# A change to a kernel

A Trainium2 kernel in Tile. Each change is traced through the code before it is run; then its result is given, and at the end why.

## The inputs

From the reference program:

~~~python
kernel_name = 'mk_cond_resid_d1_seqx_r4_d36b50'
def setup_inputs(seed: int=0):
    np.random.seed(seed)
    _w = jnp.asarray
    def _rec_inputs():
        import jax
        import jax.numpy as jnp
        _rk = jax.random.key(seed)
        x = -0.0005207 + 1.001 * jax.random.normal(jax.random.fold_in(_rk, 1), (8, 512, 256), jnp.float32)
        _lenS = 512 - jax.random.randint(jax.random.fold_in(_rk, 7), (8,), 0, max(1, 512 // 4) + 1, jnp.int32)
        _lenS2 = 512 - jax.random.randint(jax.random.fold_in(_rk, 8), (8,), 0, max(1, 512 // 4) + 1, jnp.int32)
        fside_Bx8_0 = jax.random.uniform(jax.random.fold_in(_rk, 11), (8, 8), jnp.float32, 0.0, 0.556406)
        condB_sharedgateprob = jax.random.uniform(jax.random.fold_in(_rk, 12), (8,), jnp.float32, 0.0, 0.794948)
        return (x, fside_Bx8_0, condB_sharedgateprob)
    x, fside_Bx8_0, condB_sharedgateprob = _rec_inputs()
    def _L0_cond_setup():
        import jax, jax.numpy as jnp
        import numpy as np
        E, B, S, D, F = (8, 2, 256, 256, 1024)
        key = jax.random.key(seed)
        ks = jax.random.split(key, 9)
        sc_d = 1.0 / np.sqrt(D)
        sc_f = 1.0 / np.sqrt(F)
        hidden_states = jax.random.normal(ks[0], (B, S, D), dtype=jnp.float32)
        gating_probs = jax.nn.softmax(jax.random.normal(ks[1], (B, E), dtype=jnp.float32), axis=-1)
        shared_gate_prob = jax.nn.sigmoid(jax.random.normal(ks[2], (B, 1), dtype=jnp.float32))
        Wg = jax.random.normal(ks[3], (E, D, F), dtype=jnp.float32) * sc_d
        Wu = jax.random.normal(ks[4], (E, D, F), dtype=jnp.float32) * sc_d
        Wd = jax.random.normal(ks[5], (E, F, D), dtype=jnp.float32) * sc_f
        Sg = jax.random.normal(ks[6], (D, F), dtype=jnp.float32) * sc_d
        Su = jax.random.normal(ks[7], (D, F), dtype=jnp.float32) * sc_d
        Sd = jax.random.normal(ks[8], (F, D), dtype=jnp.float32) * sc_f
        return {'hidden_states': hidden_states, 'gating_probs': gating_probs, 'shared_gate_prob': shared_gate_prob, 'Wg': Wg, 'Wu': Wu, 'Wd': Wd, 'Sg': Sg, 'Su': Su, 'Sd': Sd}
    _L0_cond_all = _L0_cond_setup()
    _L0_cond_in = {k: v for k, v in _L0_cond_all.items() if k in ('Wg', 'Wu', 'Wd', 'Sg', 'Su', 'Sd')}
    del _L0_cond_all
    return {'x': x, 'fside_Bx8_0': fside_Bx8_0, 'condB_sharedgateprob': condB_sharedgateprob, 'L0_cond_Wg': _L0_cond_in['Wg'], 'L0_cond_Wu': _L0_cond_in['Wu'], 'L0_cond_Wd': _L0_cond_in['Wd'], 'L0_cond_Sg': _L0_cond_in['Sg'], 'L0_cond_Su': _L0_cond_in['Su'], 'L0_cond_Sd': _L0_cond_in['Sd']}
~~~

## The kernel

This version passes the check below.

~~~python
from contextlib import ExitStack
import concourse.bass as bass
import concourse.tile as tile
from concourse import mybir
from concourse.bass import ts
from concourse.masks import make_identity
from concourse._compat import with_exitstack
F32 = mybir.dt.float32
AF = mybir.ActivationFunctionType
ALU = mybir.AluOpType
PSUM = bass.MemoryType.PSUM
@with_exitstack
def kernel_body(
    ctx: ExitStack,
    tc: tile.TileContext,
    x: bass.AP,
    gates: bass.AP,
    shared_gate: bass.AP,
    Wg: bass.AP,
    Wu: bass.AP,
    Wd: bass.AP,
    Sg: bass.AP,
    Su: bass.AP,
    Sd: bass.AP,
    out: bass.AP,
):
    nc = tc.nc
    B, S, D = x.shape
    E, _, F = Wg.shape
    P = 128
    NT = S // P
    NE = E + 1
    NI = 4
    GRP = F // (NI * P)
    NH = B // NI
    CI = (0.0, 1.0, -1.0, 2.0)
    PAIRS = ((1, 0), (0, 2), (3, 0), (1, 2), (3, 1), (3, 2))
    OWN = (0, 1, 2, 3)
    const = ctx.enter_context(tc.tile_pool(name="const", bufs=1))
    wpool = ctx.enter_context(tc.tile_pool(name="w", bufs=5))
    atpool = ctx.enter_context(tc.tile_pool(name="at", bufs=3))
    upool = ctx.enter_context(tc.tile_pool(name="u", bufs=3))
    xpool = ctx.enter_context(tc.tile_pool(name="xp", bufs=4))
    vpool = ctx.enter_context(tc.tile_pool(name="v", bufs=3))
    bpool = ctx.enter_context(tc.tile_pool(name="b", bufs=2))
    ppool = ctx.enter_context(tc.tile_pool(name="p", bufs=6))
    ddpool = ctx.enter_context(tc.tile_pool(name="dd", bufs=8))
    hpool = ctx.enter_context(tc.tile_pool(name="h", bufs=11))
    sumpool = ctx.enter_context(tc.tile_pool(name="sum", bufs=8))
    tpool = ctx.enter_context(tc.tile_pool(name="t", bufs=2))
    apool = ctx.enter_context(tc.tile_pool(name="ap", bufs=1))
    zpool = ctx.enter_context(tc.tile_pool(name="z", bufs=6))
    spool = ctx.enter_context(tc.tile_pool(name="s", bufs=4))
    dpool = ctx.enter_context(tc.tile_pool(name="d", bufs=2))
    iopool = ctx.enter_context(tc.tile_pool(name="io", bufs=2))
    dram = ctx.enter_context(
        tc.tile_pool(name="dram", bufs=1, space=bass.MemoryType.DRAM)
    )
    ps_g = ctx.enter_context(tc.tile_pool(name="ps_g", bufs=3, space=PSUM))
    ps_o = ctx.enter_context(tc.tile_pool(name="ps_o", bufs=1, space=PSUM))
    ident = const.tile([P, P], F32, name="ident")
    make_identity(nc, ident)
    gp = nc.gpsimd
    ve = nc.vector
    def weights(e):
        return (Wg[e], Wu[e], Wd[e]) if e < E else (Sg, Su, Sd)
    coef = const.tile([P, NE, B], F32, name="coef")
    gt = const.tile([P, B, E], F32, name="gt")
    sgt = const.tile([P, B], F32, name="sgt")
    def load_gates():
        nc.scalar.dma_start(
            gt.rearrange("p b e -> p (b e)"),
            gates.rearrange("b e -> (b e)").partition_broadcast(P),
        )
        nc.scalar.dma_start(sgt, shared_gate.partition_broadcast(P))
    def make_coef():
        rest = const.tile([P, B], F32, name="rest")
        gp.tensor_scalar(rest, sgt, -1.0, 1.0, ALU.mult, ALU.add)
        for e in range(E):
            gp.tensor_tensor(coef[:, e, :], gt[:, :, e], rest, ALU.mult)
        gp.tensor_copy(coef[:, E, :], sgt)
    scratch = {}
    outgoing = []
    xhub = {}
    xdram = {}
    turned = [False, False]
    po_next = [0]
    held = [False, False]
    def new_po(name, turns=False):
        k = po_next[0]
        if held[k]:
            k = 1 - k
        if not turns:
            po_next[0] = 1 - k
        return ps_o.tile([P, S], F32, tag=f"po{k}", name=name), k
    def load_rows(pool, tag, b):
        rows = []
        for c in range(2):
            t = pool.tile([P, 2, D], F32, tag=tag, name=f"xin{b}_{c}")
            nc.sync.dma_start(
                t, x[b].rearrange("(p t) d -> p t d", t=NT)[:, 2 * c : 2 * c + 2, :]
            )
            rows.append(t)
        return rows
    def load_turned(to, b):
        at = x[b].rearrange("(c r t) d -> r t c d", r=32, t=NT)
        for k in (1, 0):
            for q in range(4):
                nc.sync.dma_start(
                    to[k][ts(q, 32)].rearrange("r (t c d) -> r t c d", t=NT, d=32),
                    at[:, :, :, ts(4 * k + q, 32)],
                )
    def first_products(u, rows):
        xt = xhub[0, 0] = xpool.tile([P, 2, S], F32, tag="x", name="x0_0")
        banks = []
        for k in range(2):
            pt, n = new_po(f"ptx0_0_{k}")
            turned[n] = True
            banks.append(pt)
        for m in range(2):
            u.bank[0, 0, m] = new_bank(u, m, "c00")
        def half(t, c):
            return t.rearrange("d (l t h) -> d l t h", l=4, h=32)[:, :, 2 * c : 2 * c + 2]
        def bring(c, k):
            at = banks[k].rearrange("d (l t h) -> d t h l", l=4, h=32)
            for t in range(2):
                nc.tensor.transpose(at[:, 2 * c + t], rows[c][:, t, ts(k, P)], ident)
            (nc.scalar.copy if k else ve.tensor_copy)(half(xt[:, k], c), half(banks[k], c))
        def product(c, m):
            nc.tensor.matmul(
                half(u.bank[0, 0, m], c), u.raw[0][:, m, 0], half(xt[:, 0], c),
                start=c == 0, stop=True, skip_group_check=True,
            )
        bring(0, 0)
        bring(0, 1)
        product(0, 0)
        bring(1, 0)
        product(0, 1)
        bring(1, 1)
        product(1, 0)
        product(1, 1)
    def turn_x(h, rows):
        for i in range(1, NI):
            xt = xpool.tile([P, 2, S], F32, tag="x", name=f"x{h}_{i}")
            for n_, k in enumerate((1, 0)):
                pt, n = new_po(f"ptx{h}_{i}_{k}")
                at = pt.rearrange("d (l t h) -> d t h l", l=4, h=32)
                for t in range(NT):
                    nc.tensor.transpose(at[:, t], rows[i][t // 2][:, t % 2, ts(k, P)], ident)
                turned[n] = True
                if k == 1:
                    nc.scalar.copy(xt[:, 1], pt)
                else:
                    ve.scalar_tensor_tensor(
                        xt[:, 0], xt[:, 1], -CI[i], pt, ALU.mult, ALU.add
                    )
                if n_ == 1:
                    xhub[h, i] = xt
                yield
    def prepare(h):
        def tile_of(name):
            return iopool.tile([P, 2, S], F32, tag="io", name=f"{name}{h}")
        for i in range(NI):
            to = xdram[h, i] = dram.tile([P, 2, S], F32, tag=f"xd{h}_{i}", name=f"xd{h}_{i}")
            rows = [
                zpool.tile([P, S], F32, tag="z", name=f"xin{i}_{k}_{h}") for k in range(2)
            ]
            load_turned(rows, NI * h + i)
            yield
            yield
            both = tile_of(f"xt{i}_")
            for k in (1, 0):
                ve.transpose(both[:, k], rows[k])
                if k == 0 and CI[i] != 0.0:
                    ve.scalar_tensor_tensor(
                        both[:, 0], both[:, 1], -CI[i], both[:, 0], ALU.mult, ALU.add
                    )
                yield
            yield
            for k in (1, 0):
                nc.sync.dma_start(to[:, k], both[:, k])
            yield
        for p, (i, j) in enumerate(PAIRS):
            d = CI[i] - CI[j]
            to = dram.tile([P, 3, S], F32, tag=f"xs{h}_{p}", name=f"xs{h}_{p}")
            at = {}
            for n in (i, j):
                at[n] = tile_of(f"f{p}_{n}_")
                nc.sync.dma_start(at[n], xdram[h, n])
            yield
            yield
            v, B_i, B_j = at[i][:, 0], at[i][:, 1], at[j][:, 1]
            gp.tensor_tensor(v, v, at[j][:, 0], ALU.subtract)
            if d != 1.0:
                gp.tensor_scalar(v, v, 1.0 / d, 0.0, ALU.mult, ALU.add)
            yield
            gp.tensor_tensor(B_j, v, B_j, ALU.add)
            yield
            gp.tensor_tensor(B_i, v, B_i, ALU.add)
            yield
            yield
            yield
            for k, made in enumerate((v, B_j, B_i)):
                nc.sync.dma_start(to[:, k], made)
            scratch[h, p] = to
            yield
    def load_x(h, i):
        xhub[h, i] = xpool.tile([P, 2, S], F32, tag="x", name=f"x{h}_{i}")
        nc.sync.dma_start(xhub[h, i], xdram[h, i])
    def x_difference(u, p):
        i, j = PAIRS[p]
        if u.n == 0 and p in (3, 4):
            v = iopool.tile([P, 2, S], F32, tag="io", name=f"v{u.name}_{p}")[:, 0]
        else:
            v = vpool.tile([P, S], F32, tag="v", name=f"v{u.name}_{p}")
        if (u.h, p) not in scratch:
            d = CI[i] - CI[j]
            ve.tensor_sub(v, xhub[u.h, i][:, 0], xhub[u.h, j][:, 0])
            if d != 1.0:
                nc.scalar.mul(v, v, 1.0 / d)
        else:
            nc.sync.dma_start(v, scratch[u.h, p][:, 0])
        u.V[p] = v
    def x_sums(u, p):
        i, j = PAIRS[p]
        v = u.V[p]
        b = bpool.tile([P, 2, S], F32, tag="b", name=f"b{u.name}_{p}")
        if (u.h, p) not in scratch:
            ve.tensor_add(b[:, 0], v, xhub[u.h, j][:, 1])
            gp.tensor_tensor(b[:, 1], v, xhub[u.h, i][:, 1], ALU.add)
            scratch[u.h, p] = dram.tile(
                [P, 3, S], F32, tag=f"xs{u.h}_{p}", name=f"xs{u.h}_{p}"
            )
            u.store.append((scratch[u.h, p], v, b))
        else:
            nc.sync.dma_start(b, scratch[u.h, p][:, 1:3])
        u.VB[p] = b
    def store_forms(u):
        for to, v, b in u.store:
            nc.sync.dma_start(to[:, 0], v)
            nc.sync.dma_start(to[:, 1:3], b)
        u.store = []
    def touch_banks():
        banks = [
            pool.tile([P, S], F32, tag=tag, name=f"touch{tag}{k}")
            for pool, tag, n in ((ps_g, "g0", 3), (ps_g, "g1", 3), (ps_o, "po0", 1), (ps_o, "po1", 1))
            for k in range(n)
        ]
        zero = zpool.tile([P, 2 * S], mybir.dt.bfloat16, tag="z", name="zero")[:, :S]
        ve.memset(zero, 0.0)
        warm = const.tile([P, 1], F32, name="warm")
        nc.scalar.activation(warm, ident[:, 0:1], AF.Silu)
        for bank in banks:
            nc.tensor.matmul(bank, zero[:, 0:P], zero, start=True, stop=True)
    class Unit:
        pass
    units = []
    for h in range(NH):
        for e in range(NE):
            for g in range(GRP):
                u = Unit()
                u.n, u.h, u.e, u.g = len(units), h, e, g
                u.opens = e == 0 and g == 0
                u.closes = e == NE - 1 and g == GRP - 1
                u.name = f"{h}_{e}_{g}"
                u.raw, u.at, u.U, u.W, u.V, u.VB = {}, {}, {}, {}, {}, {}
                u.Ps, u.Ds, u.f, u.bank, u.h_ = {}, {}, {}, {}, {}
                u.sg, u.rows, u.cols, u.X, u.store = {}, {}, {}, {}, []
                u.sums = []
                u.ad, u.Ud, u.Wd = {}, {}, {}
                units.append(u)
    def load_w(u, i, queue=nc.sync):
        if i not in u.raw:
            u.raw[i] = wpool.tile([P, 2, 2, P], F32, tag="w", name=f"w{u.name}_{i}")
        t = u.raw[i]
        for m in range(2):
            queue.dma_start(
                t[:, m],
                weights(u.e)[m][:, ts(NI * u.g + i, P)].rearrange(
                    "(k p) f -> p k f", p=P
                ),
            )
    def make_at(u, i):
        raw = u.raw[i]
        if CI[i] == 0.0:
            u.at[i] = raw[:, :, 1]
            return
        t = atpool.tile([P, 2, P], F32, tag="at", name=f"at{u.name}_{i}")
        at_of(t, CI[i], raw[:, :, 0], raw[:, :, 1])
        u.at[i] = t
    def at_of(t, c, a, A):
        if c == -1.0:
            gp.tensor_tensor(t, A, a, ALU.subtract)
        else:
            gp.tensor_tensor(t, a, A, ALU.add)
            if c == 2.0:
                gp.tensor_tensor(t, t, a, ALU.add)
    def w_difference(u, p):
        i, j = PAIRS[p]
        U = upool.tile([P, 2, P], F32, tag="u", name=f"u{u.name}_{p}")
        gp.tensor_tensor(U, u.at[i], u.at[j], ALU.subtract)
        u.U[p] = U
    def w_sums(u, p):
        i, j = PAIRS[p]
        d = CI[i] - CI[j]
        W = bpool.tile([P, 2, 2, P], F32, tag="wb", name=f"wb{u.name}_{p}")
        a = [u.raw[k][:, :, 0] for k in (i, j)]
        if d != 1.0:
            for r in range(2):
                nc.scalar.mul(W[:, r], a[r], d)
                a[r] = W[:, r]
        gp.tensor_tensor(W[:, 0], u.U[p], a[0], ALU.subtract)
        gp.tensor_tensor(W[:, 1], a[1], u.U[p], ALU.subtract)
        u.W[p] = W
    def load_d(u):
        t = dpool.tile([P, NI, D], F32, tag="wd", name=f"wd{u.name}")
        r0 = NI * u.g * P
        nc.sync.dma_start(
            t, weights(u.e)[2][r0 : r0 + NI * P].rearrange("(c p) d -> p c d", p=P)
        )
        u.raw_d = t
    def make_ad(u):
        a, A = u.raw_d[:, :, 0:P], u.raw_d[:, :, P : 2 * P]
        t = dpool.tile([P, NI - 1, P], F32, tag="ad", name=f"ad{u.name}")
        for i in range(NI):
            u.ad[i] = A[:, i]
            if CI[i] != 0.0:
                u.ad[i] = t[:, i - 1]
                at_of(u.ad[i], CI[i], a[:, i], A[:, i])
        u.a2 = dpool.tile([P, NI, P], F32, tag="a2", name=f"a2{u.name}", bufs=1)
        gp.tensor_scalar(u.a2, a, 2.0, 0.0, ALU.mult, ALU.add)
    def d_forms(u, p):
        i, j = PAIRS[p]
        lo, hi = min(i, j), max(i, j)
        U = upool.tile([P, P], F32, tag="ud", name=f"ud{u.name}_{p}", bufs=6)
        gp.tensor_tensor(U, u.ad[i], u.ad[j], ALU.subtract)
        W = upool.tile([P, 2, P], F32, tag="wd", name=f"wd{u.name}_{p}", bufs=6)
        at, d = U.unsqueeze(1).to_broadcast([P, 2, P]), CI[i] - CI[j]
        for c, a in ((2.0, u.a2), (1.0, u.raw_d)):
            if d >= c:
                gp.tensor_tensor(W, at, a[:, lo : hi + 1 : hi - lo, 0:P], ALU.subtract)
                at, d = W, d - c
        u.Ud[p] = U
        u.Wd[p] = {lo: W[:, 0], hi: W[:, 1]}
    def new_bank(u, m, name, spare=False):
        if spare and u.n == 0:
            turned[m] = False
            return ps_o.tile([P, S], F32, tag=f"po{m}", name=f"{name}{m}_{u.name}")
        return ps_g.tile([P, S], F32, tag=f"g{m}", name=f"{name}{m}_{u.name}")
    def finish(u, m, i, j, bank):
        if m == 0:
            s = spool.tile([P, S], F32, tag="sg", name=f"sg{i}{j}_{u.name}")
            nc.scalar.activation(s, bank, AF.Silu)
            u.sg[i, j] = s
        else:
            b = NI * u.h + j
            t = hpool.tile([P, S], F32, tag="h", name=f"h{i}{j}_{u.name}")
            ve.scalar_tensor_tensor(
                t, u.sg[i, j], coef[:, u.e, b : b + 1], bank, ALU.mult, ALU.mult
            )
            u.h_[i, j] = t
    def P_step(u, i, m):
        if (i, i, m) not in u.bank:
            bank = u.bank[i, i, m] = new_bank(u, m, f"c{i}{i}", i == 3)
            nc.tensor.matmul(
                bank, u.raw[i][:, m, 0], xhub[u.h, i][:, 0], start=True, stop=True
            )
        bank = u.bank[i, i, m]
        if i < 3:
            t = ppool.tile([P, S], F32, tag="p", name=f"P{i}{m}_{u.name}")
            nc.scalar.copy(t, bank)
            u.Ps[i, m] = t
        for p, (k, j) in enumerate(PAIRS):
            if max(k, j) == i:
                o = u.Ps[min(k, j), m]
                t = o
                if i < 3:
                    t = zpool.tile([P, S], F32, tag="z", name=f"f{k}{j}{m}_{u.name}")
                if k == i:
                    ve.tensor_sub(t, o, bank)
                else:
                    ve.tensor_sub(t, bank, o)
                u.f[p, m] = t
    def Q_step(u, i, m):
        bank = u.bank[i, i, m]
        nc.tensor.matmul(
            bank, u.at[i][:, m], xhub[u.h, i][:, 1],
            start=False, stop=True, skip_group_check=True,
        )
        t = ddpool.tile([P, S], F32, tag="dd", name=f"D{i}{m}_{u.name}")
        u.Ds[i, m] = t
        if u.n == 0 and m == 1:
            nc.scalar.copy(t, bank)
        finish(u, m, i, i, bank)
        if u.n or m == 0:
            nc.scalar.copy(t, bank)
    def seed(u, p):
        i, j = PAIRS[p]
        for m in range(2):
            u.bank[j, i, m] = new_bank(u, m, f"c{j}{i}")
            nc.scalar.copy(u.bank[j, i, m], u.f[p, m])
    def R1_step(u, p, m):
        i, j = PAIRS[p]
        bank = u.bank[j, i, m]
        nc.tensor.matmul(
            bank, u.U[p][:, m], u.V[p], start=False, stop=True, skip_group_check=True
        )
        other = new_bank(u, m, f"c{i}{j}")
        u.bank[i, j, m] = other
        ve.tensor_sub(other, u.Ds[j, m], bank)
    def R_step(u, p, m, r):
        i, j = PAIRS[p] if r == 0 else PAIRS[p][::-1]
        bank = u.bank[i, j, m]
        nc.tensor.matmul(
            bank, u.W[p][:, r, m], u.VB[p][:, r],
            start=False, stop=True, skip_group_check=True,
        )
        if r == 1:
            ve.tensor_add(bank, bank, u.Ds[j, m])
        finish(u, m, i, j, bank)
    def h_sums(u, p):
        i, j = PAIRS[p]
        if u.n + 1 == len(units):
            return
        u.X[p] = tpool.tile([P, S], F32, tag="t", name=f"X{p}_{u.name}")
        ve.tensor_sub(u.X[p], u.h_[j, i], u.h_[i, j])
        for k, l in ((i, j), (j, i)):
            for which, n in (("rows", k), ("cols", l)):
                u.sums.append((which, n, (k, l)))
    def add_sum(u):
        which, n, at = u.sums.pop(0)
        sums = getattr(u, which)
        first = n not in sums
        if first:
            sums[n] = sumpool.tile([P, S], F32, tag="sum", name=f"{which}{n}_{u.name}")
        gp.tensor_tensor(sums[n], u.h_[n, n] if first else sums[n], u.h_[at], ALU.add)
    def flush_sums(u, which, n):
        while any(w == which and k == n for w, k, _ in u.sums):
            add_sum(u)
    def closes(u):
        return u.n + (2 if u.h + 1 == NH else 1) == len(units) * (u.h + 1) // NH
    def down(u, acc):
        def tile_of(key):
            acc[key] = apool.tile(
                [P, S], F32, tag=f"acc{key[0]}{key[1]}", name=f"acc{key[0]}{key[1]}_{u.h}"
            )
            return acc[key]
        def put(key, bank, s):
            if key not in acc:
                if s == 1.0:
                    nc.scalar.copy(tile_of(key), bank)
                else:
                    nc.scalar.mul(tile_of(key), bank, s)
            elif s == 1.0:
                ve.tensor_add(acc[key], bank, acc[key])
            elif s == -1.0:
                ve.tensor_sub(acc[key], acc[key], bank)
            else:
                ve.scalar_tensor_tensor(acc[key], bank, s, acc[key], ALU.mult, ALU.add)
        def seeded(key, w, b):
            po, k = new_po(f"{key[0]}{key[1]}_{u.name}")
            full = key in acc and not turned[k]
            turned[k] = False
            if full:
                nc.scalar.copy(po, acc[key])
            nc.tensor.matmul(
                po, w, b, start=not full, stop=True, skip_group_check=full
            )
            return po, full
        def carried(key, w, b):
            po, full = seeded(key, w, b)
            if full:
                nc.scalar.copy(acc[key], po)
            else:
                put(key, po, 1.0)
            return po if full else acc[key]
        def single(key, w, b):
            po, k = new_po(f"{key[0]}{key[1]}_{u.name}")
            turned[k] = False
            nc.tensor.matmul(po, w, b, start=True, stop=True)
            return po, k
        def pair(p):
            i, j = PAIRS[p]
            d = CI[i] - CI[j]
            A, k = single(("r", p), u.Wd[p][i], u.h_[i, j])
            put(("B", j), A, 1.0)
            held[k] = True
            yield
            args = u.Wd[p][j], u.h_[j, i]
            if p in OWN and not closes(u):
                carried(("S", p), *args)
            else:
                if p in OWN:
                    o, full = seeded(("S", p), *args)
                    if not full:
                        ve.tensor_add(o, o, acc["S", p])
                else:
                    o, _ = single(("s", p), *args)
                put(("B", i), o, -1.0)
                put(("V", p), o, -1.0)
            yield
            nc.tensor.matmul(
                A, u.Ud[p], u.X[p], start=False, stop=True, skip_group_check=True
            )
            if closes(u):
                ve.tensor_add(A, A, acc["V", p])
                put(("b", i), A, 1.0 / d)
                put(("b", j), A, -1.0 / d)
            else:
                put(("V", p), A, 1.0)
            held[k] = False
            po_next[0] = 1 - k
            yield
        done = {}
        for what in (0, 1, 2, 3, 4, "p0", "q0", 5, "q1", "p1", "q2", "p2", "q3", "p3"):
            if isinstance(what, int):
                yield from pair(what)
                continue
            i = int(what[1])
            if what[0] == "p":
                flush_sums(u, "rows", i)
                done[what] = carried(("b", i), u.raw_d[:, i, 0:P], u.rows[i])
            else:
                flush_sums(u, "cols", i)
                if closes(u):
                    carried(("B", i), u.ad[i], u.cols[i])
                else:
                    po, _ = single(("q", i), u.ad[i], u.cols[i])
                    put(("B", i), po, 1.0)
                done[what] = True
            if closes(u) and f"p{i}" in done and f"q{i}" in done:
                if CI[i] != 0.0:
                    put(("B", i), done[f"p{i}"], -CI[i])
                for r in (0, 1):
                    ends[u.h, i, r] = acc["bB"[r], i]
            yield
    def residual(acc, h):
        for i in range(NI):
            c, b, B = CI[i], acc["b", i], acc["B", i]
            v, A = xhub[h, i][:, 0], xhub[h, i][:, 1]
            for to, x_, s in ((b, v, 1.0), (b, A, c), (B, A, 1.0 + c * c), (B, v, c)):
                if s == 1.0:
                    ve.tensor_add(to, to, x_)
                elif s == -1.0:
                    ve.tensor_sub(to, to, x_)
                elif s != 0.0:
                    ve.scalar_tensor_tensor(to, x_, s, to, ALU.mult, ALU.add)
                else:
                    continue
                yield
    BACK = [(0, 1), (0, 0), (2, 1), (2, 0), (1, 1), (1, 0), (3, 1), (3, 0)]
    backs = {}
    def turn_back(h, i, r):
        if i not in backs:
            backs[i] = iopool.tile([P, S // 32, 2, 32], F32, tag="io", name=f"to{h}_{i}")
        t = backs[i]
        ve.transpose(t[:, :, r], ends.pop((h, i, r)).rearrange("p (c d) -> p c d", d=32))
        if (i, 1 - r) not in BACK[BACK.index((i, r)):]:
            del backs[i]
            at = out[NI * h + i].rearrange("s (k q d) -> q s k d", k=2, d=32)
            for q in range(4):
                outgoing.append((at[q], t[ts(q, 32)]))
    last_rows = {}
    tails = {}
    ended = {}
    end_rows = {}
    def end_step(kind, i):
        if kind == "turn":
            t = iopool.tile([P, 2, S], F32, tag="io", name=f"end{i}")
            for r in range(2):
                ve.transpose(t[:, r], ends.pop((NH - 1, i, r)))
            ended[i] = t
        elif kind == "store":
            to = end_rows[i] = dram.tile([S, D], F32, tag=f"end{i}", name=f"endrows{i}")
            at = to.rearrange("(c r t) d -> r t c d", r=32, t=NT)
            for r in range(2):
                for q in range(4):
                    outgoing.append((
                        at[:, :, :, ts(4 * r + q, 32)],
                        ended[i][ts(q, 32), r].rearrange("r (t c d) -> r t c d", t=NT, d=32),
                    ))
        else:
            at = end_rows[i].rearrange("(p t) d -> p t d", t=NT)
            last_rows[i] = xpool.tile([P, NT, D], F32, tag="x", name=f"endin{i}")
            nc.sync.dma_start(last_rows[i], at)
    def tail(u, i, j, c):
        first = (j, c) not in tails
        if first:
            pool, tag = (ps_g, f"g{c}") if j == 2 else (ps_o, f"po{c}")
            tails[j, c] = pool.tile([P, 2, D], F32, tag=tag, name=f"tail{j}_{c}")
        for t in range(2):
            nc.tensor.matmul(
                tails[j, c][:, t], u.h_[i, j][:, ts(2 * c + t, P)], u.raw_d[:, i],
                start=first and t == 0, stop=True, skip_group_check=True,
            )
    def store_rows(j, c):
        b = NI * (NH - 1) + j
        xr = last_rows[j][:, 2 * c : 2 * c + 2]
        for t in (0, 1) if j == NI - 1 and c == 1 else (slice(0, 2),):
            ve.tensor_add(xr[:, t], tails[j, c][:, t], xr[:, t])
            at = out[b].rearrange("(p c t) d -> p c t d", c=2, t=2)[:, c]
            nc.sync.dma_start(at[:, t], xr[:, t])
    def hub_steps(u):
        crowded = u.opens or u.n + 1 == len(units)
        steps = "Q00 Q01 P10 P11 P20 P21 Q10 Q11 Q20 Q21 P30 P31 R00 "
        for what in (steps + ("R01 Q30 Q31" if crowded else "Q30 R01 Q31")).split():
            yield what[0], int(what[1]), int(what[2])
    def gate_up(u, nxt):
        def differences(p):
            x_difference(u, p)
            w_difference(u, p)
        def sums(p):
            x_sums(u, p)
            w_sums(u, p)
        for p, make in ((0, w_difference), (0, w_sums), (1, w_difference), (1, w_sums)):
            make(u, p)
        if u.n:
            make_at(u, 3)
        w_difference(u, 2)
        ahead = ((0, x_difference), (0, x_sums), (1, x_difference), (1, x_sums), (2, x_difference))
        if u.n:
            for p, make in ahead:
                make(u, p)
        step = 0
        for kind, i, m in hub_steps(u):
            if (kind, i, m) == ("P", 3, 0) and u.n or (kind, i, m) == ("Q", 1, 0) and u.n == 0:
                seed(u, 0)
            if (kind, i, m) == ("P", 3, 0) and u.n == 0:
                seed(u, 1)
            if kind == "Q":
                Q_step(u, i, m)
            elif kind == "P":
                P_step(u, i, m)
                if u.n == 0 and m == 1 and i in (1, 3):
                    for p, make in ahead[:2] if i == 1 else ahead[2:3]:
                        make(u, p)
            else:
                R1_step(u, 0, m)
            step += 1
            if step == 2 and u.n and nxt is not None:
                make_ad(u)
            if step in (3, 5, 7, 9, 11, 13) and u.n and nxt is not None:
                d_forms(u, (step - 3) // 2)
            yield
        if u.n == 0:
            for p, make in ahead[3:]:
                make(u, p)
            make_ad(u)
            for p in range(len(PAIRS)):
                d_forms(u, p)
        for p in range(len(PAIRS)):
            last = p + 1 == len(PAIRS)
            if p + 3 < len(PAIRS):
                differences(p + 3)
            if nxt is not None:
                if p >= 2:
                    load_w(nxt, p - 2)
                    if p < 5:
                        make_at(nxt, p - 2)
            store_forms(u)
            if p == 5 and nxt is not None:
                load_d(nxt)
            if not last and u.n:
                seed(u, p + 1)
            for m in range(2):
                if not last:
                    R1_step(u, p + 1, m)
                elif nxt is not None:
                    P_step(nxt, 0, m)
                yield
                for r in range(2):
                    R_step(u, p, m, r)
                    if m == 1 and r == 1:
                        h_sums(u, p)
                        if u.n == 0 and p + 2 < len(PAIRS):
                            seed(u, p + 2)
                        if p + 2 < len(PAIRS):
                            sums(p + 2)
                    yield
    HUB = "GGD" * 8
    BLOCK = "GGDGGDGGD"
    ORDER = HUB + BLOCK * 6
    FIRST = "TGGTGGTGG" + "G" * 16 + BLOCK * 5
    LAST = HUB + BLOCK + "GGXGGXGGX" * 5 + "X" * 17
    TAILS = [
        tuple(int(n) for n in what)
        for what in (
            "000 100 001 101 200 201 300 301 110 111 010 011 210 211 310 311 "
            "220 020 120 221 021 121 330 030 130 331 031 131 320 321 230 231"
        ).split()
    ]
    END_STEPS = {
        7: (("turn", 0), ("store", 0)), 16: (("turn", 1), ("store", 1)),
        20: (("turn", 2), ("store", 2)), 24: (("turn", 3), ("store", 3)),
        22: (("load", 0),), 31: (("load", 1),), 38: (("load", 2),), 45: (("load", 3),),
    }
    TAKE = 22
    ends = {}
    since_close = 1000
    AHEAD_AT = (8, 11, 14, 17, 20)
    REST_IN, REST_AT = range(11, 16), (7, 13, 19)
    BACK_AT = (6,10,11,13,15,18,20,23)
    HAND = {mybir.EngineType.PE, mybir.EngineType.Pool}
    by_hand = ExitStack()
    by_hand.enter_context(
        tc.manual_schedule(engines=HAND | {mybir.EngineType.Activation})
    )
    load_w(units[0], 0, nc.scalar)
    load_gates()
    touch_banks()
    loaded = []
    for i in range(NI):
        loaded.append(load_rows(hpool, "h", i))
        if i:
            load_w(units[0], i)
    turning = turn_x(0, loaded)
    first_products(units[0], loaded[0])
    for m in range(2):
        P_step(units[0], 0, m)
    load_d(units[0])
    make_coef()
    for i in range(NI):
        make_at(units[0], i)
    behind, acc, ahead = iter(()), {}, prepare(1)
    for u in units:
        final = u.closes
        if u.opens and u.h:
            since_close = 0
        nxt = units[u.n + 1] if u.n + 1 < len(units) else None
        g = gate_up(u, nxt)
        nG = nD = 0
        for what in FIRST if u.n == 0 else LAST if nxt is None else ORDER:
            if what == "G":
                if nG == TAKE:
                    for _ in behind:
                        pass
                    if u.opens:
                        acc = {}
                        rest = residual(acc, u.h)
                    behind = down(u, acc) if nxt is not None else iter(())
                if final and nxt is not None and nG in (18, 21, 24, 27):
                    load_x(u.h + 1, (nG - 18) // 3)
                if nxt is None:
                    for what_, i in END_STEPS.get(nG, ()):
                        end_step(what_, i)
                if outgoing:
                    nc.sync.dma_start(*outgoing.pop(0))
                if nG > TAKE and nG % 2 == 0 and u.sums:
                    add_sum(u)
                for _ in range(2 if u.n and units[u.n - 1].opens else 1):
                    if nG < TAKE and u.n and units[u.n - 1].sums:
                        add_sum(units[u.n - 1])
                next(g)
                nG += 1
            elif what == "T":
                for _ in range(2):
                    next(turning, None)
            elif what == "X":
                i, j, c = TAILS.pop(0)
                tail(u, i, j, c)
                if all(at[1:] != (j, c) for at in TAILS):
                    store_rows(j, c)
            else:
                next(behind, None)
                since_close += 1
                nD += 1
                if u.n >= 2 and nD in AHEAD_AT:
                    next(ahead, None)
                if nD in REST_AT and u.n % (len(units) // NH) in REST_IN:
                    next(rest, None)
                if u.opens and since_close in BACK_AT:
                    turn_back(u.h - 1, *BACK[BACK_AT.index(since_close)])
        for _ in g:
            pass
        if u.closes:
            for _ in ahead:
                pass
        if u.n == 0:
            by_hand.close()
            by_hand.enter_context(tc.manual_schedule(engines=HAND))
        for _ in turning:
            pass
    by_hand.close()
_INS = [
    "x",
    "fside_Bx8_0",
    "condB_sharedgateprob",
    "L0_cond_Wg",
    "L0_cond_Wu",
    "L0_cond_Wd",
    "L0_cond_Sg",
    "L0_cond_Su",
    "L0_cond_Sd",
]
_OUTS = [((8, 512, 256), "float32")]
def kernel(**inputs):
    import numpy as _np
    import concourse.bacc as _bacc
    import concourse.tile as _tile
    from concourse import mybir as _mybir
    from concourse.bass_utils import run_bass_kernel_spmd as _run
    nc = _bacc.Bacc("TRN2", target_bir_lowering=False, num_devices=1)
    arrays, args = {}, []
    for name in _INS:
        a = _np.ascontiguousarray(inputs[name])
        arrays[f"in_{name}_dram"] = a
        args.append(nc.dram_tensor(f"in_{name}_dram", a.shape, _mybir.dt.from_np(a.dtype), kind="ExternalInput").ap())
    for i, (shape, dtype) in enumerate(_OUTS):
        dt = _mybir.dt.from_np(_np.dtype(dtype))
        args.append(nc.dram_tensor(f"out_{i}_dram", shape, dt, kind="ExternalOutput").ap())
    with _tile.TileContext(nc) as tc:
        kernel_body(tc, *args)
    r = _run(nc, [arrays], core_ids=[0])
    got = tuple(r.results[0][f"out_{i}_dram"] for i in range(len(_OUTS)))
    return got[0]
~~~

## The check

Each version is built for the chip and then run in the instruction-level simulator with its race detector on. The run must end, and the outputs must be finite and agree with the reference within bounds. A version can fail by a data race, a semaphore race, a deadlock, NaN or inf, wrong values, a read of memory that it has not written, or a refusal by the build. The simulator fills memory that was never written with NaN and refuses most reads of bytes that still belong to an earlier tile. Tile gives a tile its slot at its first write; tiles of one tag take their slots in the order in which the code first writes them, while other ready work may be reordered; a deadlock over slots is found when the kernel is built.

## Change 1, to the kernel above

~~~diff
--- before.py
+++ after.py
@@ -366,10 +366,13 @@
                 bank, u.raw[i][:, m, 0], xhub[u.h, i][:, 0], start=True, stop=True
             )
         bank = u.bank[i, i, m]
-        if i < 3:
-            t = ppool.tile([P, S], F32, tag="p", name=f"P{i}{m}_{u.name}")
+        if i < 3 or u.n == 0:
+            pool, tag = (ppool, "p") if i < 3 else (sumpool, "sum")
+            t = pool.tile([P, S], F32, tag=tag, name=f"P{i}{m}_{u.name}")
             nc.scalar.copy(t, bank)
             u.Ps[i, m] = t
+            if i == 3:
+                bank = t
         for p, (k, j) in enumerate(PAIRS):
             if max(k, j) == i:
                 o = u.Ps[min(k, j), m]
@@ -405,9 +408,10 @@
         nc.tensor.matmul(
             bank, u.U[p][:, m], u.V[p], start=False, stop=True, skip_group_check=True
         )
-        other = new_bank(u, m, f"c{i}{j}")
-        u.bank[i, j, m] = other
-        ve.tensor_sub(other, u.Ds[j, m], bank)
+    def other_step(u, p, m):
+        i, j = PAIRS[p]
+        other = u.bank[i, j, m] = new_bank(u, m, f"c{i}{j}")
+        ve.tensor_sub(other, u.Ds[j, m], u.bank[j, i, m])
     def R_step(u, p, m, r):
         i, j = PAIRS[p] if r == 0 else PAIRS[p][::-1]
         bank = u.bank[i, j, m]
@@ -522,12 +526,9 @@
                 done[what] = carried(("b", i), u.raw_d[:, i, 0:P], u.rows[i])
             else:
                 flush_sums(u, "cols", i)
-                if closes(u):
-                    carried(("B", i), u.ad[i], u.cols[i])
-                else:
-                    po, _ = single(("q", i), u.ad[i], u.cols[i])
-                    put(("B", i), po, 1.0)
-                done[what] = True
+                po, _ = single(("q", i), u.ad[i], u.cols[i])
+                put(("B", i), po, 1.0)
+                done[what] = po
             if closes(u) and f"p{i}" in done and f"q{i}" in done:
                 if CI[i] != 0.0:
                     put(("B", i), done[f"p{i}"], -CI[i])
@@ -621,7 +622,7 @@
         if u.n:
             for p, make in ahead:
                 make(u, p)
-        step = 0
+        step, first = 0, [("P", 1, 1), ("Q", 2, 1), ("P", 3, 1)]
         for kind, i, m in hub_steps(u):
             if (kind, i, m) == ("P", 3, 0) and u.n or (kind, i, m) == ("Q", 1, 0) and u.n == 0:
                 seed(u, 0)
@@ -631,11 +632,12 @@
                 Q_step(u, i, m)
             elif kind == "P":
                 P_step(u, i, m)
-                if u.n == 0 and m == 1 and i in (1, 3):
-                    for p, make in ahead[:2] if i == 1 else ahead[2:3]:
-                        make(u, p)
             else:
                 R1_step(u, 0, m)
+                other_step(u, 0, m)
+            if u.n == 0 and (kind, i, m) in first:
+                p, make = ahead[first.index((kind, i, m))]
+                make(u, p)
             step += 1
             if step == 2 and u.n and nxt is not None:
                 make_ad(u)
@@ -670,6 +672,8 @@
                 yield
                 for r in range(2):
                     R_step(u, p, m, r)
+                    if r == 0 and not last:
+                        other_step(u, p + 1, m)
                     if m == 1 and r == 1:
                         h_sums(u, p)
                         if u.n == 0 and p + 2 < len(PAIRS):
@@ -698,12 +702,12 @@
     ends = {}
     since_close = 1000
     AHEAD_AT = (8, 11, 14, 17, 20)
-    REST_IN, REST_AT = range(11, 16), (7, 13, 19)
+    REST_IN, REST_AT = range(11, 16), (13, 18, 23)
     BACK_AT = (6,10,11,13,15,18,20,23)
-    HAND = {mybir.EngineType.PE, mybir.EngineType.Pool}
+    HAND = {mybir.EngineType.PE, mybir.EngineType.Pool, mybir.EngineType.DVE}
     by_hand = ExitStack()
     by_hand.enter_context(
-        tc.manual_schedule(engines=HAND | {mybir.EngineType.Activation})
+        tc.manual_schedule(engines=HAND | {mybir.EngineType.Activation, mybir.EngineType.DVE})
     )
     load_w(units[0], 0, nc.scalar)
     load_gates()
~~~

### Trace

1. Inventory.
- `P_step`: in unit 0, i=3 also gets an SBUF copy from `sumpool` tag "sum", and local `bank` becomes that tile.
- `R1_step` splits: `other_step` takes the g0/g1 tile and writes `Ds - bank`.
- `down`: the q products always use `single` plus `put`; `done[what]` is now `po`.
- `gate_up`: unit 0's `ahead[0..2]` are made after P11, Q21 and P31; `other_step` follows R00/R01 and each `R_step` with r=0 except the last pair's.
- `REST_AT` becomes (13,18,23).
- DVE joins the hand-ordered engines.

2. `P_step` with i=3. Does a later reader lose the PSUM accumulator? `Q_step` reads `u.bank[3,3,m]`, and only the local name is rebound. The subs for pairs (3,0), (3,1), (3,2) read `o` and `t`, both written earlier, both SBUF and [P,S]. `u.Ps[3,m]` has no other reader, since `min(k,j)` is at most 2. "sum" has 8 slots; unit 0's 8 rows/cols tiles start after G 22, when both copies are dead. The Q30 matmul must follow the copy, a tracked overlap on the same tile.

3. Banks of g0 in unit 0, in written order. Q00 frees c00; c11, c22 and seed(0)'s c01 hold 3. Q10 and Q20 free two; seed(1) takes c20, P30 uses po0, and other c10 makes 3. In p=0, `R1_step(1,0)` takes none; `R_step(0,0,0)` finishes c10; `other_step(1,0)` takes its slot. r=1 frees c01 and seed(2) takes that. At p=3: seeded 3, other 3, seeded 4, again 3. At p=5 `P_step(nxt,0,m)` finds one free, since pair 4's last bank was freed. The old position would have wanted a fourth tile with DVE in order; the moved line removes that.

4. g banks in later units. c01, c33 and c10 make 3 after R00; Q30 frees c33 before p=0's `seed(u, 1)`. In the uncrowded order "Q30 R01 Q31", g1 holds c01, c33, c10: also 3. Q31 then frees one.

5. Does `other_step` read the right value? It needs bank[j,i] after R1 and before that pair's r=1 matmul. R1(p+1,m) is written first, and R_step(p+1,m,1) comes only in the next p. Within the same p the r=0/r=1 matmuls are on pair p's own banks. The tensor_sub has one PSUM input, so the one-PSUM-input rule of the Trainium skill's PSUM page holds. The matmul onto `other` without a start flag adds where the has_written bit is set; `touch_banks` and every later full-bank matmul set it.

6. Unit 0's moved forms. V[0] after P11 needs xhub[0,1]; the first T ran two turning steps, which set it. `x_sums` 0 after Q21 precedes R_step(0). V[1] after P31 needs xhub[0,2], made at the second T, and R1(1) comes later. `ahead[3:]` supplies the rest.

7. `down`, q products. In the closing units ("B", i) already exists in acc, so `put` adds `po` on DVE: the same sum. `done["p1"]` may be a PSUM tile; for i=1,2,3 q comes before p, so nothing reuses its bank before the put with -CI[i]. For i=0 that put is skipped. `single` starts with start=True, so old bits do not matter.

8. Residual. Yields are 2+4+4+4 = 14; five units times 3 give 15 nexts. It ends in local unit 15, before closing in unit 17 (16 in the second half). Could an add fall between `nc.scalar.copy(po, acc)` and the copy back, and be lost? `carried` has no yield inside.

9. DVE in order: does any first write need a release written behind it? h has 11 slots. Unit 0 starts with 8 row tiles; two are freed by `first_products` and the others by the three T's. Steady peak is near 8 (00,11,22,33,10,01,02,20 around G 27). The last unit reaches 9 at G 45 and G 51. X has 2: X1 is written at G 27, D3 reads X0 after it; X2 at G 33 uses X0's slot.

10. z has 6 slots. A unit holds f0, f1 and f3 for both m, i.e. 6, before seed(0). `prepare` nexts run 5 per unit from unit 2; loads are nexts 1, 7, 13, 19 and the k=0 transposes 4, 10, 16, 22. Rows of i=3 load in unit 5 and are transposed at nexts 21 and 22, unit 6's D8 and D11. In unit 6's P21 the wanted count is 8, and DVE stops at f1 for m=1 with the transposes behind it. Deadlock? f0 for both m is read by seed(0), on Activation, which is not in `HAND` after unit 0. Its banks c01 come after c22, already written by PE, and use c00's slots freed by Q00/Q01. Both copies can run, free two z slots, and exactly f1 and f3 for m=1 fit. Unit 5 holds one row and needs one. In unit 0, where Activation is in order too, no row is held and 6 suffices.

11. io and acc. `turn_back` tiles begin at D6, 11, 15, 20. Tile 0's four DMAs pop within four G's after D10, before D15; tile 2's after D13, before D20. New acc tiles begin at D12 with B0, whose old tile is transposed at D6; B2 at D15 against D11; B1 at D24 against D15. End tiles: turns at G 7, 16, 20, 24; end0's stores pop at G 7-14, end1's at 16-23. Each slot is released by earlier-written DMAs.

12. Tails. (1,c) reuses po{c} after `store_rows(0,c)`, whose input load is written at G 22, after end0's last store at G 14. PE waits only for work written earlier. v and b pools keep their order; sg needs at most 2 or 3 of 4; Ds has 8 and its last reads are inside the unit.

13. Weighing. Values are unchanged by algebra and no new operand breaks an engine rule. The riskiest new access is the z write of f1/f3 in unit 6 under in-order DVE; `seed(u, 0)` on the freely scheduled Activation engine closes it. The builder's handling of a hand-ordered DVE is not printed; some risk of a slot deadlock remains. The forecast is that the version passes.

Verdict before the run: it passes the check (chance of passing: 82 in 100).

### Result

The version passed the check. It also gave the right result on a Trainium2 chip.

## Why change 1 passed

A near version deadlocked:

~~~text
DeadlockException: Deadlock detected!
Tile w0_0_1_1_574 (needed by I-575, InstDMACopy from kernel.py::277) is waiting for a slot of tag 'w' of pool 'w' (bufs=5); all of that tag's slots are held by w0_0_0_0_124, w0_0_0_1_157, w0_0_0_2_164, w0_0_0_3_171, w0_0_1_0_520.
Tile wd0_1_0_1153 (needed by I-1154, InstDMACopy from kernel.py::318) is waiting for a slot of tag 'wd' of pool 'd' (bufs=2); all of that tag's slots are held by wd0_0_0_199, wd0_0_1_677.
Tile c021_0_0_0_433 (needed by I-434, InstTensorTensor from kernel.py::413) is waiting for a slot of tag 'g1' of pool 'ps_g' (bufs=3); all of that tag's slots are held by c011_0_0_0_312, c101_0_0_0_362, c201_0_0_0_340.
[cut]
~~~

From that version to this one:

~~~diff
--- before.py
+++ after.py
@@ -409,7 +409,8 @@
             bank, u.U[p][:, m], u.V[p], start=False, stop=True, skip_group_check=True
         )
-        other = new_bank(u, m, f"c{i}{j}")
-        u.bank[i, j, m] = other
-        ve.tensor_sub(other, u.Ds[j, m], bank)
+    def other_step(u, p, m):
+        i, j = PAIRS[p]
+        other = u.bank[i, j, m] = new_bank(u, m, f"c{i}{j}")
+        ve.tensor_sub(other, u.Ds[j, m], u.bank[j, i, m])
     def R_step(u, p, m, r):
         i, j = PAIRS[p] if r == 0 else PAIRS[p][::-1]
@@ -634,4 +635,5 @@
             else:
                 R1_step(u, 0, m)
+                other_step(u, 0, m)
             if u.n == 0 and (kind, i, m) in first:
                 p, make = ahead[first.index((kind, i, m))]
@@ -671,4 +673,6 @@
                 for r in range(2):
                     R_step(u, p, m, r)
+                    if r == 0 and not last:
+                        other_step(u, p + 1, m)
                     if m == 1 and r == 1:
                         h_sums(u, p)
~~~

The tightest place is the three-slot g1 tag in unit 0. When the hub steps end, c01 and c10 of pair 0 and the seeded c20 hold all three slots. The near version lets `R1_step(u, 1, 1)` open c02 at once, with a `ve.tensor_sub`. A free slot needs `finish` of c10, which for m == 1 is a `ve.scalar_tensor_tensor` written later, in `R_step(u, 0, 1, 0)`. With `mybir.EngineType.DVE` under `manual_schedule`, the subtraction blocks the instruction that would free its slot.

The message names this: c021 waits on g1, held by c011, c101 and c201. The w and wd waits are likely consequences. Tag g0 escapes this cycle because its `finish` is a Silu on Activation, not behind that subtraction on DVE.

Here `if r == 0 and not last: other_step(u, p + 1, m)` places the subtraction after c10's `finish`. It still reads the seeded bank after its R1 matmul and before that pair's r=1 work. The original kernel opened the tile early too, but its DVE was not ordered by hand, so the later instruction could go first.

The deciding rule, that slots go in first-write order and a hand-ordered engine cannot pass a blocked write, comes from the code, the stated slot rules and the message.

The trace in hindsight. The forecast was right. Step 3 decided it: it counted three held banks and saw that the old position "would have wanted a fourth tile with DVE in order". It did not say why g1 in particular closes the cycle, namely the m == 1 `finish` on DVE.

Step 9 is false in "Steady peak is near 8 (00,11,22,33,10,01,02,20 around G 27)". In written order h10 has its last read at G 26, so seven tiles remain at G 27. Eleven slots cover either count.

Step 13 left the builder's handling of a hand-ordered DVE open. The pass settles that for this version's slots, including the z case of step 10, and the separate chip run gave the right result.

To carry over. When an engine is newly put in hand order, check each slot-taking first write on it: the instruction that releases the needed slot must not stand later on that same engine. Count each tag separately, since here g0 and g1 are released by different engines.
